# A change to a kernel

A Trainium2 kernel in raw Bass. Each change is traced through the code before it is run; then its result is given, and at the end why.

## The inputs

The reference program's inputs, by name, type and shape:

~~~text
x: float32 [8, 512, 512]
ctx_512: float32 [8, 64, 128]
L0_xattn_Wq: float32 [512, 512]
L0_xattn_Wkv_expand: float32 [1024, 128]
L0_xattn_Wout: float32 [512, 512]
L0_ffn_router_w: float32 [8, 512]
L0_ffn_wg: float32 [8, 512, 256]
L0_ffn_wu: float32 [8, 512, 256]
L0_ffn_wd: float32 [8, 256, 512]
L0_ffn_sg_w: float32 [512, 256]
L0_ffn_sg_b: float32 [256]
L0_ffn_su_w: float32 [512, 256]
L0_ffn_su_b: float32 [256]
L0_ffn_sd_w: float32 [256, 512]
L0_ffn_sd_b: float32 [512]
~~~

## The kernel

This version passes the check below. Parts that the changes do not touch are left out, as marked.

~~~python
import concourse.bass as bass
from concourse import mybir
from contextlib import ExitStack
F32 = mybir.dt.float32
F16 = mybir.dt.float16
I32 = mybir.dt.int32
U32 = mybir.dt.uint32
ALU = mybir.AluOpType
ACT = mybir.ActivationFunctionType
AX = mybir.AxisListType
P = 128
B, S, H = 8, 512, 512
NH, HD = 16, 32
SK, L = 64, 128
E, I = 8, 256
C = H // P
CI = I // P
PAIRS = NH // 2
HPC = P // HD
TPB = S // P
T = B * S // P
TOKENS = T * P
SLOTS = 2 * T + E - 1
VW = HD + 1
ROW = H + E
Y_RING = 4
ADD_BEHIND = 6
LAG = 6
ROUTE_AT = 10
HOT_AT = ROUTE_AT + 7
# ... lines 31 to 36 stand in the diff
GU = C * 2 * I
WE = GU + CI * H
PIECE = 512
PIECES = WE // PIECE
W_UP = 2.0 ** 14
X_UP = 2.0 ** 11
# ... lines 43 to 45 left out
XW = 1.0 / (X_UP * W_UP)
M_CTX, M_WK, M_WV, M_WQ, M_WO, M_GU, M_DOWN, M_BIAS, M_R = range(9)
N_MAG = 9
MAGS = N_MAG - M_WO
(S_K, S_V, S_EXP, S_X1, S_GU, S_HID, S_BASE, S_R, S_TMP, S_TMP2) = range(10)
N_SC = 10
def xattn_moe(nc, x, ctxT, wqT, wkT, wvT, woT, routerT, experts, shared, sh_b, sd_b, out):
    xn_dram = nc.dram_tensor("normed_tokens", [TOKENS, ROW], F32, kind="Internal").ap()
# ... lines 54 to 56 left out
    with stack:
        def sb(name, shape, dt=F32):
            return stack.enter_context(nc.sbuf_tensor(name, shape, dt))
        def sem(name):
            return stack.enter_context(nc.semaphore(name))
# ... lines 62 to 70 left out
        ctx_sb, wk_sb, wv_sb, wq_raw, wo_raw, sh_raw, r_raw = staged
        ctx_sb = ctx_sb.rearrange("p (b d k) -> p b d k", b=B, d=2)
        w_sh = sb("w_sh", [P, 2, WE], F16)
        w_q = sb("w_q", [P, 2, C * H], F16)
        w_o = sb("w_o", [P, 2, C * H], F16)
        w_r = sb("w_r", [P, 2, C * E], F16)
        sizes = (C * B * SK, B * PAIRS * HD, C * HPC * SK, PAIRS * 2 * VW)
        kv_store = sb("kv_store", [P, sum(sizes)])[:, :]
        k_all, v_all, k_bd, v_bd = [kv_store[:, sum(sizes[:n]):sum(sizes[:n + 1])].bitcast(F16) for n in range(4)]
        k_all = k_all.rearrange("p (v c k) -> p v c k", v=2, c=C)
        v_all = v_all.rearrange("p (v b r d) -> p v b r d", v=2, b=B, r=PAIRS)
        k_bd = k_bd.rearrange("p (v c h k) -> p v c h k", v=2, c=C, h=HPC)
        v_bd = v_bd.rearrange("p (v r h w) -> p v r h w", v=2, r=PAIRS, h=2)
        bd_flat = kv_store[:, sum(sizes[:2]):]
# ... lines 85 to 91 stand in the diff
        mag_max = sb("mag_max", [MAGS, 2])
        mag_diag = sb("mag_diag", [MAGS, 2, MAGS])
        ones_rows = sb("ones_rows", [MAGS, P])
        pow2 = sb("pow2", [P, N_MAG])
        inv2 = sb("inv2", [P, N_MAG])
        sc = sb("sc", [P, N_SC])
        emag = sb("emag", [P, 3])
        emax = sb("emax", [P, 3])
        epow = sb("epow", [P, E, 2])
        einv = sb("einv", [P, E, 2])
        esc = sb("esc", [P, E, 2])
        x_in = sb("x_in", [P, 4, ROW])
        xn1 = sb("xn1", [P, H])
        xn1T = sb("xn1T", [P, 2, C, P], F16)
        qT = sb("qT", [P, 2, C, P], F16)
        probs = sb("probs", [P, NH, SK])
        probsT = sb("probsT", [P, 2, PAIRS, P], F16)
        attn = sb("attn", [P, NH, HD])
        attnT = sb("attnT", [P, 2, C, P], F16)
        xy = sb("xy", [P, 2, H])
        x1, base = xy[:, 0, :], xy[:, 1, :]
        xn2 = sb("xn2", [P, 2, ROW])
        xn2T = sb("xn2T", [P, 2, C, P], F16)
# ... lines 115 to 121 stand in the diff
        stats = sb("stats", [P, 2, 6])
        moments = sb("moments", [P, 2, 2])
        rstd = sb("rstd", [P, 2, 3])
        recip = sb("recip", [P, NH])
        head_max = sb("head_max", [P, NH])
        logits = sb("logits", [P, T, E])
        TE = T * E
# ... lines 129 to 132 left out
        te = dict(t=T, e=E)
# ... lines 134 to 164 left out
        GATE_BANK, UP_BANK, DOWN_BANK, XG_BANK, RANK_BANK, HOT_BANK = (5, 7), (2, 3), (0, 1), (4, 6), 4, 6
# ... lines 166 to 169 left out
        y_w_terms = sb("y_w_terms", [P, E])
        psum = stack.enter_context(nc.psum_tensor("psum", [P, 8, 512], F32))
        def bank(n, k=1):
            return psum[:, n:n + k, :].rearrange("p n w -> p (n w)")
        def flat(t4):
            return t4.rearrange("p c q -> p (c q)")
        waits_met = sem("waits_met")
        ctx_in, wq_in, wo_in, wsh_in, bias_in = [sem(n) for n in ("ctx_in", "wq_in", "wo_in", "wsh_in", "bias_in")]
# ... lines 178 to 185 stand in the diff
            sem(n) for n in ("expert_in", "e_mags", "e_mags_stored", "e_mags_back", "e_chain", "e_scales_ready",
                             "piece_hi", "piece_split")]
        xa_loaded = [sem(f"xa_loaded{i}") for i in range(2)]
        xr_loaded = [sem(f"xr_loaded{i}") for i in range(2)]
        ln_chain = [sem("ln1_chain"), sem("ln2_chain")]
        ln_var = [sem("ln1_var"), sem("ln2_var")]
        ln_eps = [sem("ln1_eps"), sem("ln2_eps")]
        ln_pow = [sem("ln1_pow"), sem("ln2_pow")]
# ... lines 194 to 201 stand in the diff
            "attnT_mm", "attnT_hi", "attnT_ready", "proj_mm", "x1_ready", "x1b_ready")]
        xn2_ready, xn2T_mm, xn2T_hi, xn2T_ready, xT_stored, router_mm, logits_ready, logits_stored, base_stored = [
            sem(n) for n in ("xn2_ready", "xn2T_mm", "xn2T_hi", "xn2T_ready", "xT_stored", "router_mm",
                             "logits_ready", "logits_stored", "base_stored")]
        xn2_stored = [sem(f"xn2_stored{i}") for i in range(2)]
        route_const, route_chain, both_ready, rank_mm = [sem(n) for n in (
            "route_const", "route_chain", "both_ready", "rank_mm")]
        hot_ready, hot_used = sem("hot_ready"), sem("hot_used")
        gather_ready, add_ready, experts_ready, tables_ready = [sem(n) for n in (
            "gather_ready", "add_ready", "experts_ready", "tables_ready")]
        adds_ready, add_turn = sem("adds_ready"), sem("add_turn")
        y_added = [sem(f"y_added{i}") for i in range(2)]
        gathered = [sem(f"gathered{i}") for i in range(4)]
        shared_in = [sem(f"shared_in{i}") for i in range(4)]
        base_back = [sem(f"base_back{i}") for i in range(Y_RING)]
        y_stored = [sem(f"y_stored{i}") for i in range(Y_RING)]
# ... lines 218 to 223 stand in the diff
            return not isinstance(tile, int) or 0 <= tile < T
        def wait(eng, semaphore, value):
            if not isinstance(value, int) or value > 0:
                eng.wait_ge(semaphore, value)
        def plain(eng):
            eng.sem_inc(waits_met, 1)
# ... lines 230 to 268 left out
        def _(sp):
            def load_x(tile, j):
                wait(sp, xn1_ready, tile - 1)
                sp.dma_start(x_in[:, j % 2, 0:H], x[bass.ds(tile * P, P), :]).then_inc(xa_loaded[j % 2], 16)
            def load_again(tile, j):
                wait(sp, x1_ready, tile - 1)
                sp.dma_start(x_in[:, 2 + j % 2, 0:H], x[bass.ds(tile * P, P), :]).then_inc(xr_loaded[j % 2], 16)
            def load_expert(e):
                sp.dma_start(exp_raw[:, bass.ds(e * WE, WE)],
                             experts[:, bass.ds(e, 1), :].rearrange("p o w -> p (o w)")).then_inc(expert_in, 16)
            def through_dram(e):
                here = mag_dram[bass.ds(e * P * 3, P * 3)]
# ... lines 281 to 284 left out
            def step(b, j):
                tile = TPB * b + j
                t3, t5, t6 = tile - 3, tile - 5, tile - 6
                if live(tile + 1) and not (isinstance(b, int) and (b, j) == (0, 0)):
                    load_x(tile + 1, j + 1)
                if live(t3):
                    load_again(t3, j + 1)
# ... lines 292 to 305 stand in the diff
                if j == 0 and e is not None:
                    sp.wait_ge(expert_in, 16 * e)
                    load_expert(e)
                if live(t5):
# ... lines 310 to 315 stand in the diff
                if j == 3 and found(b) is not None:
                    through_dram(b)
            def load_shared(n):
                if n >= 4:
                    sp.wait_ge(up_mm, n - 3)
                else:
                    sp.wait_ge((q_mm, scores_mm, av_mm, av_mm)[n], T)
# ... lines 323 to 347 left out
            sp.dma_start(wo_raw, woT).then_inc(wo_in, 16)
            sp.dma_start(r_raw, routerT).then_inc(wsh_in, 16)
            sp.dma_start(sh_raw, shared).then_inc(wsh_in, 16)
# ... lines 351 to 376 left out
            def turn_hid(t):
                sp.wait_ge(parts_ready, t + 1)
                wait(sp, down_mm, T + t - 3)
                sp.dma_start_transpose(hidT[:, t % 4, :, :, :].rearrange("p v c q -> p (v c) q"),
                                       hid_parts[:, t % 2, :, :].rearrange("p v i -> p (v i)")
# ... lines 382 to 388 left out
                    turn_hid(t)
                if t >= 4:
                    pass_turn(t - 1)
# ... lines 392 to 408 stand in the diff
            def inv_std(which, tile):
                pool.wait_ge(ln_var[which], tile + 1)
                wait(pool, (xn1_ready, xn2_ready)[which], tile)
                plain(pool)
                pool.tensor_scalar(rstd[:, which, 0:1], moments[:, which, 1:2], EPS, None, ALU.add).then_inc(ln_eps[which], 1)
                pool.wait_ge(ln_eps[which], tile + 1)
                pool.tensor_tensor(rstd[:, which, 1:2], rstd[:, which, 0:1], minus_half[:, :],
                                   ALU.pow).then_inc(ln_pow[which], 1)
                pool.wait_ge(ln_pow[which], tile + 1)
                plain(pool)
                pool.tensor_scalar(rstd[:, which, 2:3], moments[:, which, 0:1], -1.0, rstd[:, which, 1:2],
                                   ALU.mult, ALU.mult).then_inc(ln_rstd[which], 1)
            def low_piece(e, k):
                pool.wait_ge(piece_hi, 2 * (e * PIECES + k + 1))
# ... lines 423 to 428 stand in the diff
                    plain(pool)
                    pool.tensor_copy(k_bd[rows, :, :, h, :], k_all[rows, :, :, bass.ds(b * SK, SK)]).then_inc(k_bd_ready, 1)
                    pool.wait_ge(k_bd_ready, HPC * b + h + 1)
            def batch_values(b):
                for h in range(2):
                    rows = slice(SK * h, SK * h + SK)
                    plain(pool)
                    pool.tensor_copy(v_bd[rows, :, :, h, 0:HD],
                                     v_all[rows, :, bass.ds(b, 1), :, :].rearrange("p v o r d -> p v (o r) d")
                                     ).then_inc(v_bd_ready, 1)
# ... lines 439 to 445 stand in the diff
                if j == 3 and live(t3):
                    wait(pool, av_mm, t3)
                    if isinstance(t3, int) and t3 == 0:
# ... lines 449 to 454 stand in the diff
                    wait(pool, scores_mm, t2 + 1)
# ... lines 456 to 461 stand in the diff
                if live(t4):
                    inv_std(1, t4)
                    pool.wait_ge(x1_ready, t4 + 1)
                    wait(pool, base_stored, 16 * t4)
                    if isinstance(t4, int) and t4 == 0:
                        pool.wait_ge(bias_in, 32)
# ... lines 468 to 473 stand in the diff
            with pool.Fori(2, B) as b:
                for j in range(TPB):
                    step(b, j)
# ... lines 477 to 484 left out
            pool.affine_select(out=tri, in_=tri, compare_op=ALU.is_ge, fill=0.0, base=-1,
# ... lines 486 to 500 left out
            pool.wait_ge(logits_stored, 16 * T)
            def gather(t):
                wait(pool, y_w_ready, t - 3)
# ... lines 504 to 506 left out
            def add(t):
                pool.wait_ge(y_ready, T + t + 1)
                wait(pool, y_added[t % 2], 16 * (t // 2))
                if t in (1, 2):
                    pool.wait_ge(y_added[(t - 1) % 2], 16 * ((t + 1) // 2))
                wait(pool, add_turn, t - 2)
# ... lines 513 to 527 left out
        def _(act):
            def copy(dst, src, scale, done):
                act.activation(dst, src, ACT.Copy, scale=scale).then_inc(done, 1)
            def first_weights():
                act.wait_ge(scales_ready, 1)
                act.wait_ge(k_mm, 1)
                copy(k_all[:, 0, :, :].rearrange("p c k -> p (c k)"), bank(0, 4), sc[:, S_K:S_K + 1], k_hi)
                copy(w_q[:, 0, :], wq_raw, sc[:, S_TMP:S_TMP + 1], wq_hi)
                for b in (0, 4):
                    act.wait_ge(v_mm, b + 4)
                    for h in range(2):
                        copy(*value_parts(0, b, h), sc[SK * h:SK * h + SK, S_V:S_V + 1], v_hi)
            def more_weights():
# ... lines 541 to 550 stand in the diff
                act.wait_ge(e_scales_ready, e + 1)
                wait(act, piece_split, e * PIECES + k)
                plain(act)
                copy(split_piece(e, 0, k), raw_piece(e, k), esc_now, piece_hi)
                copy(piece[:, :], raw_piece(e, k), esc_now, piece_hi)
            def step(b, j):
# ... lines 557 to 565 stand in the diff
                    act.activation(xn2[:, (j + 1) % 2, 0:H], x1, ACT.Identity, bias=rstd[:, 1, 2:3],
                                   scale=rstd[:, 1, 1:2]).then_inc(xn2_ready, 1)
# ... lines 568 to 573 stand in the diff
                if live(t3):
                    for n in range(2):
                        act.wait_ge(probsT_mm, 2 * t3 + n + 1)
                        copy(probsT_flat[:, 4 * P * n:4 * P * n + 4 * P], bank(n), P_UP, probsT_hi)
                if live(t5):
                    act.wait_ge(xn2T_mm, t5 + 1)
                    wait(act, xT_stored, 16 * t5)
                    copy(flat(xn2T[:, 0, :, :]), bank(6), X_UP, xn2T_hi)
# ... lines 582 to 589 stand in the diff
                                   scale=rstd[:, 0, 1:2]).then_inc(xn1_ready, 1)
                if pieces:
                    high_piece(e, pieces[0])
                entry_amid(tile, entry)
                if live(t2):
                    act.wait_ge(shifted, t2 + 1)
                    act.activation(probs[:, :, :], probs[:, :, :], ACT.Exp, scale=sc[:, S_EXP:S_EXP + 1]).then_inc(probs_ready, 1)
                if len(pieces) > 1:
                    high_piece(e, pieces[1])
                if isinstance(b, int) and (b, j) == (0, 0):
                    first_weights()
            def entry(n):
# ... lines 602 to 611 left out
                if elive(m):
                    wait(act, hid_ready, m)
                    if tm is None:
# ... lines 615 to 620 left out
                        wait(act, down_mm, m - 1)
# ... lines 622 to 630 left out
        def _(dve):
# ... lines 632 to 636 left out
            def magnitude(col, src):
                dve.tensor_reduce(mags[:, col:col + 1], src, AX.X, ALU.max, apply_absolute_value=True).then_inc(mags_ready, 1)
# ... lines 639 to 650 left out
            def col(table, n):
                return table[:, n:n + 1]
            def low(dst, src, scale, high, done):
                dve.scalar_tensor_tensor(dst, src, scale, high, ALU.mult, ALU.subtract).then_inc(done, 1)
            def first_weights():
# ... lines 656 to 667 left out
                dve.tensor_scalar(col(sc, S_EXP), col(sc, S_EXP), col(pow2, M_WQ), None, ALU.mult).then_inc(scales_ready, 1)
# ... lines 669 to 671 left out
                for n, b in enumerate((0, 4)):
                    for h in range(2):
                        dve.wait_ge(v_hi, 2 * n + h + 1)
                        dst, src = value_parts(1, b, h)
                        low(dst, src, sc[SK * h:SK * h + SK, S_V:S_V + 1], value_parts(0, b, h)[0], v_split)
                    if n == 0:
                        dve.wait_ge(wq_hi, 1)
                        low(w_q[:, 1, :], wq_raw, col(sc, S_TMP), w_q[:, 0, :], wq_split)
            def more_scales():
# ... lines 681 to 692 left out
                link(dve.tensor_scalar(col(sc, S_GU), col(pow2, M_GU), XW, None, ALU.mult))
                link(dve.tensor_scalar(col(sc, S_R), col(pow2, M_R), XW, None, ALU.mult))
                link(dve.tensor_scalar(col(sc, S_TMP2), col(pow2, M_BIAS), 2.0, None, ALU.mult))
                link(dve.scalar_tensor_tensor(col(sc, S_TMP2), col(pow2, M_GU), 2.0 ** 10, col(sc, S_TMP2),
                                              ALU.mult, ALU.add))
                g, inv_g = col(sc, S_BASE), col(sc, S_HID)
                link(dve.tensor_scalar(g.bitcast(I32), col(sc, S_TMP2).bitcast(I32), 0x7F800000, None, ALU.bitwise_and))
                link(dve.tensor_scalar(inv_g.bitcast(I32), g.bitcast(I32), -1.0, float(0x7F000000), ALU.mult, ALU.add))
                link(dve.tensor_scalar(inv_g, inv_g, inv_g, 2.0 ** 13, ALU.mult, ALU.mult))
                link(dve.tensor_scalar(inv_g, inv_g, col(sc, S_GU), None, ALU.mult))
                link(dve.tensor_scalar(sh_bias[:, CI:2 * CI], sh_bias[:, CI:2 * CI], col(inv2, M_GU), X_UP * W_UP,
                                       ALU.mult, ALU.mult))
# ... lines 705 to 722 stand in the diff
            def expert_magnitudes(e, n):
                if n == 0:
                    dve.wait_ge(expert_in, 16 * (e + 1))
                    wait(dve, e_mags_stored, 16 * e)
                start, size = ((0, GU // 2), (GU // 2, GU // 2), (GU, WE - GU))[n]
                plain(dve)
                dve.tensor_reduce(emag[:, n:n + 1], exp_raw[:, bass.ds(e * WE + start, size)], AX.X, ALU.max,
                                  apply_absolute_value=True).then_inc(e_mags, 1)
            def expert_scales(e):
                steps = [0]
                def after(ins):
                    steps[0] += 1
                    ins.then_inc(e_chain, 1)
                    dve.wait_ge(e_chain, 5 * e + steps[0])
                dve.wait_ge(e_mags_back, 16 * (e + 1))
# ... lines 738 to 744 stand in the diff
                after(dve.tensor_scalar(i2.bitcast(I32), p2.bitcast(I32), -1.0, float(0x7F000000), ALU.mult, ALU.add))
                dve.tensor_scalar(esc[:, bass.ds(e, 1), :].rearrange("p o n -> p (o n)"), i2, W_UP, None, ALU.mult
# ... lines 747 to 764 stand in the diff
                                      ALU.subtract).then_inc(attnT_ready, 1)
                if live(t3):
                    for n in range(2):
# ... lines 768 to 776 stand in the diff
                entry_amid(tile, entry)
                if live(t2):
# ... lines 779 to 789 stand in the diff
                                      ALU.subtract).then_inc(shifted, 1)
                if live(t4):
                    dve.wait_ge(proj_mm, t4 + 1)
                    dve.wait_ge(xr_loaded[j % 2], 16 * (TPB // 2 * b + j // 2 - 1))
                    wait(dve, x1b_ready, t4)
                    wait(dve, xn2_ready, t4)
                    dve.scalar_tensor_tensor(x1, bank(4), col(sc, S_X1), x_in[:, 2 + j % 2, 0:H], ALU.mult,
                                             ALU.add).then_inc(x1_ready, 1)
                    dve.wait_ge(x1_ready, t4 + 1)
                    stage_stats(1, x1, t4)
                if live(t3):
# ... lines 801 to 806 stand in the diff
                                      recip[:, :].rearrange("p (n q) -> p n q", n=2)[:, :, :, None].to_broadcast(
                                          [P, 2, NH // 2, HD]), ALU.mult).then_inc(attn_ready, 1)
                if j == 0 and found(b - 1) is not None:
                    expert_scales(b - 1)
                if isinstance(b, int) and (b, j) == (0, 0):
# ... lines 812 to 819 stand in the diff
                ins.then_inc(route_chain, 1)
                dve.wait_ge(route_chain, route_links[0])
            def by_te(a):
# ... lines 823 to 825 left out
            def over_e(a):
                return a[:, :, None].to_broadcast([P, T, E])
            def over_slots(a):
                return a[:, None, :].to_broadcast([P, SLOTS, E])
# ... lines 830 to 840 left out
            def route_first():
                dve.wait_ge(logits_ready, T)
# ... lines 843 to 877 left out
            def route_hot(quad):
                if quad == 0:
                    dve.wait_ge(xT_stored, 16 * T)
                wait(dve, hot_used, quad - 1)
# ... lines 882 to 951 left out
            def entry(n):
# ... lines 953 to 961 left out
                if tm is not None:
# ... lines 963 to 965 left out
                    wait(dve, y_w_ready, tm)
# ... lines 967 to 971 left out
                if elive(m):
                    dve.wait_ge(silu_ready, m + 1)
                    dve.wait_ge(up_mm, m + 1)
                    if tm is None:
                        wait(dve, hidT_ready, m)
                        up = psum[:, UP_BANK[m % 2], 0:I]
                        for o in range(CI):
                            here = slice(o * P, (o + 1) * P)
                            ins = dve.scalar_tensor_tensor(hid[:, here], up[:, here], sh_bias[:, CI + o:CI + o + 1],
# ... lines 981 to 984 left out
                    else:
                        if tm == 0:
                            dve.wait_ge(hidT_ready, m)
                        wait(dve, parts_ready, tm)
# ... lines 989 to 1006 left out
            dve.wait_ge(const_ready, 2)
            over_tiles(dve, step, entry)
        @block.tensor
        def _(pe):
            def transposes(dst, src, n, done):
                for c in range(n):
                    last = pe.transpose(dst[:, c * P:(c + 1) * P], src[:, c * P:(c + 1) * P], ident[:, :])
                last.then_inc(done, 1)
            PASSES = ((0, 0), (0, 1), (1, 0))
            def product(dst, lhsT, rhs, n, done=None):
                for c in range(n):
                    for a, z in PASSES:
                        last = pe.matmul(dst, lhsT(a, c), rhs(z, c), start=(c == 0 and a == z == 0),
                                         stop=(c == n - 1 and a == 1))
                if done is not None:
                    last.then_inc(done, 1)
            def chunks(t4):
                return lambda v, c: t4[:, v, c, :]
            def columns(w, width, first=0):
                return lambda v, c: w[:, v, first + c * width:first + (c + 1) * width]
            def spread_magnitudes(a, z):
                n = z - a
                pe.wait_ge(mags_ready, z)
                pe.transpose(psum[0:n, 6, 0:P], mags[:, a:z], ident[:, :]).then_inc(mags_turned, 1)
# ... lines 1031 to 1036 left out
            def first_products():
                pe.wait_ge(ctx_in, 4 * 16)
                for c in range(C):
                    last = pe.matmul(psum[:, c, :].rearrange("p (b k) -> p b k", b=B), wk_sb[:, c * P:(c + 1) * P],
                                     ctx_sb[:, :, 0, :], start=True, stop=True)
                last.then_inc(k_mm, 1)
                spread_magnitudes(0, M_WO)
                pe.wait_ge(scales_ready, 1)
                for b in range(4):
                    values(b)
                pe.wait_ge(k_split, 1)
# ... lines 1048 to 1054 stand in the diff
                        for a, z in PASSES:
                            last = pe.matmul(dst[:, o * P:(o + 1) * P], weights(a, c, o), xT[:, z, c, :],
                                             start=(c == 0 and a == z == 0), stop=(c == C - 1 and a == 1))
# ... lines 1058 to 1070 stand in the diff
                    pe.wait_ge(attn_ready, t4 + 1)
                    wait(pe, x1_ready, t4)
                    transposes(bank(4), attn_flat, C, attnT_mm)
                if live(t3):
                    pe.wait_ge(probs_ready, t3 + 1)
                    wait(pe, attn_ready, t3)
                    for n in range(2):
                        transposes(bank(n), probs_flat[:, 4 * P * n:4 * P * n + 4 * P], PAIRS // 2, probsT_mm)
                if live(t5):
                    pe.wait_ge(xn2_ready, t5 + 1)
                    wait(pe, logits_ready, t5)
                    transposes(bank(6), xn2[:, (j + 1) % 2, :], C, xn2T_mm)
                if live(t1):
                    pe.wait_ge(xn1_ready, t1 + 1)
                    wait(pe, xn1T_ready, t1)
                    transposes(bank(7), xn1[:, :], C, xn1T_mm)
                entry_amid(tile, entry)
                if live(t2):
                    pe.wait_ge(qT_ready, t2 + 1)
                    if isinstance(t2, int) and t2 == 0:
                        pe.wait_ge(v_split, 4)
                    wait(pe, shifted, t2)
                    if j == 2:
                        pe.wait_ge(k_bd_ready, HPC * (b + 1))
                    for c in range(C):
# ... lines 1096 to 1107 stand in the diff
                    if j == 3:
                        pe.wait_ge(v_bd_ready, 2 * (b + 1))
                    for r in range(PAIRS):
                        dst = psum[:, r // 4, (r % 4) * 2 * VW:(r % 4 + 1) * 2 * VW]
                        for a, z in PASSES:
# ... lines 1113 to 1123 stand in the diff
                pe.wait_ge(both_ready, 1)
                pe.wait_ge(route_const, 3)
                pe.wait_ge(x1_ready, T)
                pe.matmul(psum[:, RANK_BANK, 0:TE], tri, both, start=True, stop=True)
                pe.matmul(psum[:, RANK_BANK, TE:2 * TE], ones_pp, both, start=True, stop=True).then_inc(rank_mm, 1)
            def hot(quad):
                half, n = quad // (QUADS // 2), quad % 2
                pe.wait_ge(hot_ready, 16 * (quad + 1))
                for k in range(2):
                    for i in range(4):
                        last = pe.matmul(psum[:, HOT_BANK, half * SLOTS:(half + 1) * SLOTS], hot_lo[:, n, k, i, :],
                                         hot_hi[n][:, k, i, :], start=(quad % (QUADS // 2) == k == i == 0),
                                         stop=(quad % (QUADS // 2) == QUADS // 2 - 1 and (k, i) == (1, 3)))
                last.then_inc(hot_used, 1)
# ... lines 1138 to 1142 left out
            def entry(n):
# ... lines 1144 to 1149 left out
                if t is not None:
                    pe.wait_ge(gathered[t % 4], 16 * (t // 4 + 1))
                    wait(pe, xgT_ready, t - 1)
                    transposes(bank(XG_BANK[t % 2]), x_in[:, t % 4, :], C, xg_mm)
                if elive(m):
# ... lines 1155 to 1161 stand in the diff
                        turned(bank(UP_BANK[m % 2]), xgT[m % 4],
                               lambda v, c, o: w_sh[:, v, c * 2 * I + I + o * P:c * 2 * I + I + (o + 1) * P], CI, up_mm)
                    else:
                        pe.wait_ge(xgT_ready, tm + 1)
                        e = expert_now[tm % 4]
                        product(bank(GU_BANK[m % 2]), chunks(xgT[m % 4]),
                                lambda v, c: expert_part(e, v, c * 2 * I, 2 * I), C, up_mm)
                k = down_at(n)
                if k is not None:
# ... lines 1171 to 1175 left out
                    wait(pe, y_ready, k - 1)
# ... lines 1177 to 1184 left out
                if t is not None:
                    if t == 0:
                        pe.wait_ge(experts_ready, 1)
                        pe.wait_ge(piece_split, E * PIECES)
# ... lines 1189 to 1222 left out
~~~

## The check

Each version is built for the chip and then run in the instruction-level simulator with its race detector on. The run must end, and the outputs must be finite and agree with the reference within bounds. A version can fail by a data race, a semaphore race, a deadlock, NaN or inf, wrong values, a read of memory that it has not written, or a refusal by the build. The simulator fills memory that was never written with NaN and refuses most reads of bytes that still belong to an earlier tile.

## Change 1, to the kernel above

~~~diff
--- before.py
+++ after.py
@@ -31,6 +31,7 @@
 ENTRIES = T + SLOTS
 EPS = 1e-5
 BIG = 3.4e38
+MASKED = -3.0e38
 FAR = 8192.0
 TINY = 2.0 ** -50
 SCALE = float(HD) ** -0.5
@@ -85,7 +86,8 @@
         ident = sb("ident", [P, P])
         sh_bias = sb("sh_bias", [P, 4])
         sd_bias = sb("sd_bias", [P, H])
-        mask = sb("mask", [P, SK])
+        ident16 = sb("ident16", [P, P], mybir.dt.bfloat16)
+        too_late = sb("too_late", [P, SK], mybir.dt.bfloat16)
         minus_half = sb("minus_half", [P, 1])
         mags = sb("mags", [P, N_MAG])
         maxima = sb("maxima", [P, N_MAG])
@@ -115,7 +117,8 @@
         silu_g = sb("silu_g", [P, I])
         hid = sb("hid", [P, I])
         hidT = sb("hidT", [P, 4, 2, CI, P], F16)
-        hid_parts = sb("hid_parts", [P, 2, 2, I], F16)
+        xn2T_f = sb("xn2T_f", [P, H])
+        hid_parts = xn2T_f[:, :].bitcast(F16).rearrange("p (r v i) -> p r v i", r=2, v=2)
         tabs = sb("tabs", [P, 4 * SLOTS])
         piece = sb("piece", [P, PIECE])
         mag_rows = sb("mag_rows", [P, P * 3])
@@ -178,8 +181,7 @@
         const_made, const_ready, kv_zeroed = sem("const_made"), sem("const_ready"), sem("kv_zeroed")
         mags_ready, mags_turned, diag_ready, mags_spread, scale_chain, scales_ready = [sem(n) for n in (
             "mags_ready", "mags_turned", "diag_ready", "mags_spread", "scale_chain", "scales_ready")]
-        wq_hi, wq_split, wo_hi, wo_split, wsh_hi, wsh_split = [sem(n) for n in (
-            "wq_hi", "wq_split", "wo_hi", "wo_split", "wsh_hi", "wsh_split")]
+        wq_hi, wq_split, wo_split, wsh_split = [sem(n) for n in ("wq_hi", "wq_split", "wo_split", "wsh_split")]
         k_mm, k_hi, k_split, v_mm, v_hi, v_split, k_bd_ready, v_bd_ready = [sem(n) for n in (
             "k_mm", "k_hi", "k_split", "v_mm", "v_hi", "v_split", "k_bd_ready", "v_bd_ready")]
         expert_in, e_mags, e_mags_stored, e_mags_back, e_chain, e_scales_ready, piece_hi, piece_split = [
@@ -194,8 +196,7 @@
         ln_rstd = [sem("ln1_rstd"), sem("ln2_rstd")]
         xn1_ready, xn1T_mm, xn1T_hi, xn1T_ready, q_mm, qT_hi, qT_ready = [sem(n) for n in (
             "xn1_ready", "xn1T_mm", "xn1T_hi", "xn1T_ready", "q_mm", "qT_hi", "qT_ready")]
-        scores_mm, masked, max_ready, shifted, probs_ready = [sem(n) for n in (
-            "scores_mm", "masked", "max_ready", "shifted", "probs_ready")]
+        scores_mm, max_ready, shifted, probs_ready = [sem(n) for n in ("scores_mm", "max_ready", "shifted", "probs_ready")]
         probsT_mm, probsT_hi, probsT_ready, av_mm, recip_ready, attn_ready = [sem(n) for n in (
             "probsT_mm", "probsT_hi", "probsT_ready", "av_mm", "recip_ready", "attn_ready")]
         attnT_mm, attnT_hi, attnT_ready, proj_mm, x1_ready, x1b_ready = [sem(n) for n in (
@@ -218,6 +219,8 @@
         xg_mm, xgT_hi, xgT_ready, gate_mm, up_mm, silu_ready, hid_ready, hidT_hi, hidT_ready = [
             sem(n) for n in ("xg_mm", "xgT_hi", "xgT_ready", "gate_mm", "up_mm", "silu_ready", "hid_ready", "hidT_hi", "hidT_ready")]
         parts_hi, parts_ready, hid_turned = sem("parts_hi"), sem("parts_ready"), [sem(f"hid_turned{i}") for i in range(4)]
+        wo_scaled, wsh_scaled = sem("wo_scaled"), sem("wsh_scaled")
+        hot_at_ready = sem("hot_at_ready")
         down_mm, y_w_made, y_w_ready, y_ready = [sem(n) for n in (
             "down_mm", "y_w_made", "y_w_ready", "y_ready")]
         def live(tile):
@@ -292,14 +295,10 @@
                 if live(t5):
                     sp.wait_ge(x1b_ready, t5 + 1)
                     sp.dma_start(out[bass.ds(t5 * P, P), :], base).then_inc(base_stored, 16)
-                if live(t6):
-                    sp.wait_ge(logits_ready, t6 + 1)
-                    sp.dma_start(xn_dram[bass.ds(t6 * P, P), H:ROW],
-                                 logits[:, bass.ds(t6, 1), :].rearrange("p o e -> p (o e)")).then_inc(logits_stored, 16)
                 e = found(b + 1)
                 if j == 0 and isinstance(b, int) and b == 2:
-                    sp.wait_ge(wsh_split, 3)
-                    sp.wait_ge(wo_split, 1)
+                    sp.wait_ge(wsh_split, 7)
+                    sp.wait_ge(wo_split, 4)
                     sp.wait_ge(wq_split, 1)
                     sp.wait_ge(k_split, 1)
                     sp.wait_ge(v_split, 4)
@@ -310,6 +309,11 @@
                     sp.wait_ge(xn2_ready, t5 + 1)
                     sp.dma_start(xn_dram[bass.ds(t5 * P, P), 0:H], xn2[:, (j + 1) % 2, 0:H]
                                  ).then_inc(xn2_stored[(j + 1) % 2], 16)
+                if live(t6):
+                    sp.wait_ge(logits_ready, t6 + 1)
+                    sp.dma_start(xn_dram[bass.ds(t6 * P, P), H:ROW],
+                                 logits[:, bass.ds(t6, 1), :].rearrange("p o e -> p (o e)")).then_inc(logits_stored, 16)
+                if live(t5):
                     sp.wait_ge(xn2T_ready, t5 + 1)
                     sp.dma_start(xT_dram[bass.ds(t5 * P, P), :], xn2T[:, :, :, :].rearrange("p v c q -> p (v c q)")
                                  ).then_inc(xT_stored, 16)
@@ -392,17 +396,19 @@
         @block.gpsimd
         def _(pool):
             pool.memset(ident[:, :], 0.0).then_inc(const_made, 1)
-            pool.memset(mask[:, :], BIG).then_inc(const_made, 1)
+            pool.memset(too_late[:, :], 0.0).then_inc(const_made, 1)
             pool.memset(minus_half[:, :], -0.5).then_inc(const_made, 1)
             pool.wait_ge(const_made, 3)
             pool.affine_select(out=ident[:, :], in_=ident[:, :], compare_op=ALU.not_equal, fill=1.0, base=0,
                                pattern=[[-1, P]], channel_multiplier=1).then_inc(const_ready, 1)
-            pool.affine_select(out=mask[:, :], in_=mask[:, :], compare_op=ALU.is_ge, fill=-BIG, base=0,
+            pool.wait_ge(const_ready, 1)
+            pool.tensor_copy(ident16[:, :], ident[:, :]).then_inc(const_ready, 1)
+            pool.affine_select(out=too_late[:, :], in_=too_late[:, :], compare_op=ALU.is_ge, fill=MASKED, base=0,
                                pattern=[[-1, SK]], channel_multiplier=1).then_inc(const_ready, 1)
             pool.memset(ones_rows[:, :], 1.0).then_inc(const_ready, 1)
             pool.memset(bd_flat, 0.0).then_inc(kv_zeroed, 1)
             pool.wait_ge(kv_zeroed, 1)
-            pool.wait_ge(const_ready, 3)
+            pool.wait_ge(const_ready, 4)
             for h in range(2):
                 pool.memset(v_bd[SK * h:SK * h + SK, 0, :, h, HD:VW], 1.0).then_inc(kv_zeroed, 1)
             pool.wait_ge(kv_zeroed, 3)
@@ -423,6 +429,20 @@
                 plain(pool)
                 pool.tensor_tensor(split_piece(e, 1, k), piece[:, :], split_piece(e, 0, k),
                                    ALU.subtract).then_inc(piece_split, 1)
+            def low_weights(dst, scaled, start, size, done):
+                pool.tensor_tensor(dst[:, 1, start:start + size], scaled[:, start:start + size],
+                                   dst[:, 0, start:start + size], ALU.subtract).then_inc(done, 1)
+            def more_weights(tile):
+                if tile in (2, 3):
+                    pool.wait_ge(wo_scaled, 2)
+                    for k in range(2 * tile - 4, 2 * tile - 2):
+                        low_weights(w_o, wo_raw, k * PIECE, PIECE, wo_split)
+                if tile == 4:
+                    pool.wait_ge(wsh_scaled, 6)
+                    low_weights(w_r, r_raw, 0, C * E, wsh_split)
+                if tile in (5, 6, 7):
+                    for k in range(2 * tile - 10, 2 * tile - 8):
+                        low_weights(w_sh, sh_raw, k * PIECE, PIECE, wsh_split)
             def batch_keys(b):
                 for h in range(HPC):
                     rows = slice(HD * h, HD * h + HD)
@@ -439,7 +459,7 @@
                     pool.wait_ge(v_bd_ready, 2 * b + h + 1)
             def step(b, j):
                 tile = TPB * b + j
-                t2, t3, t4 = [tile - n for n in range(2, 5)]
+                t2, t3, t4, t5 = [tile - n for n in range(2, 6)]
                 e, pieces = pieces_at(b, j)
                 if live(tile):
                     inv_std(0, tile)
@@ -449,6 +469,13 @@
                         pool.wait_ge(v_split, 4)
                     pool.wait_ge(ln_rstd[0], tile + 1)
                     batch_values(b)
+                if live(t5):
+                    pool.wait_ge(xn2T_hi, 2 * (t5 + 1))
+                    if j == 3:
+                        wait(pool, v_bd_ready, 2 * (b + 1) if live(t3) else 0)
+                    plain(pool)
+                    pool.tensor_tensor(flat(xn2T[:, 1, :, :]), xn2T_f[:, :], flat(xn2T[:, 0, :, :]),
+                                       ALU.subtract).then_inc(xn2T_ready, 1)
                 if pieces:
                     low_piece(e, pieces[0])
                 if j == 1 and live(t2 + 1):
@@ -456,6 +483,8 @@
                     if isinstance(b, int) and b == 0:
                         pool.wait_ge(k_split, 1)
                     pool.wait_ge(ln_rstd[0], tile + 1)
+                    if live(t5):
+                        pool.wait_ge(xn2T_ready, t5 + 1)
                     if pieces:
                         pool.wait_ge(piece_split, e * PIECES + pieces[0] + 1)
                     batch_keys(b)
@@ -468,6 +497,8 @@
                     pool.tensor_tensor(base, x1, sd_bias[:, :], ALU.add).then_inc(x1b_ready, 1)
                 if len(pieces) > 1:
                     low_piece(e, pieces[1])
+                if isinstance(tile, int):
+                    more_weights(tile)
             for b in range(2):
                 for j in range(TPB):
                     step(b, j)
@@ -541,10 +572,15 @@
                 act.wait_ge(wo_in, 16)
                 act.wait_ge(wsh_in, 32)
                 act.wait_ge(scales_ready, 2)
-                copy(w_o[:, 0, :], wo_raw, inv2[:, M_WO:M_WO + 1], wo_hi)
-                copy(w_sh[:, 0, 0:GU], sh_raw[:, 0:GU], inv2[:, M_GU:M_GU + 1], wsh_hi)
-                copy(w_sh[:, 0, GU:WE], sh_raw[:, GU:WE], inv2[:, M_DOWN:M_DOWN + 1], wsh_hi)
-                copy(w_r[:, 0, :], r_raw, inv2[:, M_R:M_R + 1], wsh_hi)
+                copy(w_o[:, 0, :], wo_raw, inv2[:, M_WO:M_WO + 1], wo_scaled)
+                copy(wo_raw, wo_raw, inv2[:, M_WO:M_WO + 1], wo_scaled)
+            def shared_weights():
+                copy(w_r[:, 0, :], r_raw, inv2[:, M_R:M_R + 1], wsh_scaled)
+                copy(r_raw, r_raw, inv2[:, M_R:M_R + 1], wsh_scaled)
+                copy(w_sh[:, 0, 0:GU], sh_raw[:, 0:GU], inv2[:, M_GU:M_GU + 1], wsh_scaled)
+                copy(sh_raw[:, 0:GU], sh_raw[:, 0:GU], inv2[:, M_GU:M_GU + 1], wsh_scaled)
+                copy(w_sh[:, 0, GU:WE], sh_raw[:, GU:WE], inv2[:, M_DOWN:M_DOWN + 1], wsh_scaled)
+                copy(sh_raw[:, GU:WE], sh_raw[:, GU:WE], inv2[:, M_DOWN:M_DOWN + 1], wsh_scaled)
             def high_piece(e, k):
                 which = 0 if k < GU // PIECE else 1
                 esc_now = esc[:, bass.ds(e, 1), which]
@@ -557,9 +593,6 @@
                 tile = TPB * b + j
                 t1, t2, t3, t4, t5, t6 = [tile - n for n in range(1, 7)]
                 e, pieces = pieces_at(b, j)
-                if live(t6):
-                    act.wait_ge(router_mm, t6 + 1)
-                    copy(logits[:, bass.ds(t6, 1), :], psum[:, 6, 0:E], sc[:, S_R:S_R + 1], logits_ready)
                 if live(t5):
                     act.wait_ge(ln_rstd[1], t5 + 1)
                     wait(act, xn2_stored[(j + 1) % 2], 16 * (TPB // 2 * b + (j - 5) // 2))
@@ -568,6 +601,9 @@
                 if live(t2):
                     act.wait_ge(q_mm, t2 + 1)
                     copy(flat(qT[:, 0, :, :]), bank(5), Q_DOWN, qT_hi)
+                if live(t6):
+                    act.wait_ge(router_mm, t6 + 1)
+                    copy(logits[:, bass.ds(t6, 1), :], psum[:, 6, 0:E], sc[:, S_R:S_R + 1], logits_ready)
                 if live(t4):
                     act.wait_ge(attnT_mm, t4 + 1)
                     copy(flat(attnT[:, 0, :, :]), bank(4), 1.0, attnT_hi)
@@ -582,8 +618,13 @@
                 if live(t1):
                     act.wait_ge(xn1T_mm, t1 + 1)
                     copy(flat(xn1T[:, 0, :, :]), bank(7), X_UP, xn1T_hi)
+                if live(t5):
+                    wait(act, xn2T_ready, t5)
+                    copy(xn2T_f[:, :], bank(6), X_UP, xn2T_hi)
                 if isinstance(b, int) and (b, j) == (0, 2):
                     more_weights()
+                if isinstance(b, int) and (b, j) == (0, 3):
+                    shared_weights()
                 if live(tile):
                     act.wait_ge(ln_rstd[0], tile + 1)
                     act.activation(xn1[:, :], x_in[:, j % 2, 0:H], ACT.Identity, bias=rstd[:, 0, 2:3],
@@ -705,18 +746,10 @@
                 link(dve.tensor_scalar(g, g, g, 2.0 ** -13 / W_UP, ALU.mult, ALU.mult))
                 link(dve.tensor_scalar(g, g, col(pow2, M_DOWN), None, ALU.mult))
                 dve.tensor_scalar(inv2[:, M_WO:N_MAG], inv2[:, M_WO:N_MAG], W_UP, None, ALU.mult).then_inc(scales_ready, 1)
-            def more_weights():
-                dve.wait_ge(scales_ready, 2)
-                dve.wait_ge(wo_hi, 1)
-                low(w_o[:, 1, :], wo_raw, col(inv2, M_WO), w_o[:, 0, :], wo_split)
-            def shared_weights():
-                dve.wait_ge(wsh_hi, 3)
-                low(w_sh[:, 1, 0:GU], sh_raw[:, 0:GU], col(inv2, M_GU), w_sh[:, 0, 0:GU], wsh_split)
-                low(w_sh[:, 1, GU:WE], sh_raw[:, GU:WE], col(inv2, M_DOWN), w_sh[:, 0, GU:WE], wsh_split)
-                low(w_r[:, 1, :], r_raw, col(inv2, M_R), w_r[:, 0, :], wsh_split)
             def stage_stats(which, src, tile):
                 wait(dve, ln_rstd[which], tile)
                 dve.bn_stats(stats[:, which, :], src).then_inc(ln_chain[which], 1)
+            def join_stats(which, tile):
                 dve.wait_ge(ln_chain[which], tile + 1)
                 plain(dve)
                 dve.bn_aggr(moments[:, which, :], stats[:, which, :]).then_inc(ln_var[which], 1)
@@ -738,7 +771,7 @@
                 plain(dve)
                 after(dve.tensor_reduce(emax[:, :], mag_rows[:, 0:3 * P].rearrange("p (q n) -> p n q", q=P), AX.X, ALU.max))
                 after(dve.tensor_scalar(emax[:, 1:3], emax[:, 1:3], TINY, None, ALU.max))
-                after(dve.tensor_tensor(emax[:, 1:2], emax[:, 0:1], emax[:, 1:2], ALU.max))
+                after(dve.tensor_scalar(emax[:, 1:2], emax[:, 1:2], emax[:, 0:1], None, ALU.max))
                 p2 = epow[:, bass.ds(e, 1), :].rearrange("p o n -> p (o n)")
                 i2 = einv[:, bass.ds(e, 1), :].rearrange("p o n -> p (o n)")
                 after(dve.tensor_scalar(p2.bitcast(I32), emax[:, 1:3].bitcast(I32), 0x7F800000, None, ALU.bitwise_and))
@@ -747,18 +780,18 @@
                                   ).then_inc(e_scales_ready, 1)
             def step(b, j):
                 tile = TPB * b + j
-                t1, t2, t3, t4, t5 = [tile - n for n in range(1, 6)]
+                t1, t2, t3, t4 = [tile - n for n in range(1, 5)]
                 e = found(b)
                 if live(tile):
                     dve.wait_ge(xa_loaded[j % 2], 16 * (TPB // 2 * b + j // 2 + 1))
                     stage_stats(0, x_in[:, j % 2, 0:H], tile)
                 if e is not None and j in ((1, 2, 3) if isinstance(b, int) and b == 0 else (0, 2, 3)):
                     expert_magnitudes(e, max(0, j - 1))
+                if live(tile):
+                    join_stats(0, tile)
                 if live(t2):
                     dve.wait_ge(qT_hi, t2 + 1)
                     low(flat(qT[:, 1, :, :]), bank(5), Q_DOWN, flat(qT[:, 0, :, :]), qT_ready)
-                if isinstance(b, int) and (b, j) == (0, 2):
-                    more_weights()
                 if live(t4):
                     dve.wait_ge(attnT_hi, t4 + 1)
                     dve.tensor_tensor(flat(attnT[:, 1, :, :]), bank(4), flat(attnT[:, 0, :, :]),
@@ -768,9 +801,6 @@
                         dve.wait_ge(probsT_hi, 2 * t3 + n + 1)
                         low(probsT_flat[:, 8 * P + 4 * P * n:8 * P + 4 * P * n + 4 * P], bank(n), P_UP,
                             probsT_flat[:, 4 * P * n:4 * P * n + 4 * P], probsT_ready)
-                if live(t5):
-                    dve.wait_ge(xn2T_hi, t5 + 1)
-                    low(flat(xn2T[:, 1, :, :]), bank(6), X_UP, flat(xn2T[:, 0, :, :]), xn2T_ready)
                 if live(t1):
                     dve.wait_ge(xn1T_hi, t1 + 1)
                     low(flat(xn1T[:, 1, :, :]), bank(7), X_UP, flat(xn1T[:, 0, :, :]), xn1T_ready)
@@ -779,11 +809,6 @@
                     dve.wait_ge(scores_mm, t2 + 1)
                     wait(dve, probsT_mm, 2 * t2)
                     scores = bank(2, 2).rearrange("p (h k) -> p h k", k=SK)
-                    if j == 2:
-                        dve.tensor_tensor(probs[:, :, :], scores, mask[:, None, :].to_broadcast([P, NH, SK]),
-                                          ALU.min).then_inc(masked, 1)
-                        dve.wait_ge(masked, b + 1)
-                        scores = probs[:, :, :]
                     dve.tensor_reduce(head_max[:, :], scores, AX.X, ALU.max).then_inc(max_ready, 1)
                     dve.wait_ge(max_ready, t2 + 1)
                     dve.tensor_tensor(probs[:, :, :], scores, head_max[:, :, None].to_broadcast([P, NH, SK]),
@@ -801,6 +826,9 @@
                     dve.wait_ge(av_mm, t3 + 1)
                     av = psum[:, 0:2, 0:4 * 2 * VW].rearrange("p n (q w) -> p n q w", w=VW)
                     dve.reciprocal(recip[:, :].rearrange("p (n q) -> p n q", n=2), av[:, :, :, HD]).then_inc(recip_ready, 1)
+                if live(t4):
+                    join_stats(1, t4)
+                if live(t3):
                     dve.wait_ge(recip_ready, t3 + 1)
                     wait(dve, attnT_mm, t3)
                     dve.tensor_tensor(attn[:, :, :].rearrange("p (n q) d -> p n q d", n=2), av[:, :, :, 0:HD],
@@ -812,8 +840,6 @@
                     first_weights()
                 if isinstance(b, int) and (b, j) == (0, 1):
                     more_scales()
-                if isinstance(b, int) and (b, j) == (0, 2):
-                    shared_weights()
             route_links = [0]
             def then(ins):
                 route_links[0] += 1
@@ -1048,7 +1074,7 @@
                 for b in range(4, B):
                     values(b)
                 pe.wait_ge(v_split, 2)
-            pe.wait_ge(const_ready, 3)
+            pe.wait_ge(const_ready, 4)
             def turned(dst, xT, weights, n, done):
                 for o in range(n):
                     for c in range(C):
@@ -1058,13 +1084,18 @@
                 last.then_inc(done, 1)
             def step(b, j):
                 tile = TPB * b + j
-                t1, t2, t3, t4, t5 = [tile - n for n in range(1, 6)]
+                t1, t2, t3, t4, t5, t6 = [tile - n for n in range(1, 7)]
                 if live(t2):
                     pe.wait_ge(xn1T_ready, t2 + 1)
                     wait(pe, qT_ready, t2)
                     if isinstance(t2, int) and t2 == 0:
                         pe.wait_ge(wq_split, 1)
                     turned(bank(5), xn1T, lambda v, c, o: w_q[:, v, c * H + o * P:c * H + (o + 1) * P], C, q_mm)
+                if live(t6):
+                    pe.wait_ge(xn2T_ready, t6 + 1)
+                    if isinstance(t6, int) and t6 == 0:
+                        pe.wait_ge(wsh_split, 1)
+                    product(psum[:, 6, 0:E], chunks(xn2T), columns(w_r, E), C, router_mm)
                 if isinstance(b, int) and (b, j) == (0, 2):
                     spread_magnitudes(M_WO, N_MAG)
                 if live(t4):
@@ -1096,12 +1127,15 @@
                         dst = psum[:, 2 + c // 2, (c % 2) * 2 * P:(c % 2) * 2 * P + 2 * P]
                         for a, z in PASSES:
                             last = pe.matmul(dst, qT[:, a, c, :], k_bd[:, z, c, :, :].rearrange("p h k -> p (h k)"),
-                                             start=(a == z == 0), stop=(a == 1))
+                                             start=(a == z == 0), stop=(a == 1 and j != 2))
+                        if j == 2:
+                            last = pe.matmul(dst.rearrange("p (h k) -> p h k", k=SK), ident16[:, :],
+                                             too_late[:, None, :].to_broadcast([P, HPC, SK]), start=False, stop=True)
                     last.then_inc(scores_mm, 1)
                 if live(t4):
                     pe.wait_ge(attnT_ready, t4 + 1)
                     if isinstance(t4, int) and t4 == 0:
-                        pe.wait_ge(wo_split, 1)
+                        pe.wait_ge(wo_split, 4)
                     product(bank(4), chunks(attnT), columns(w_o, H), C, proj_mm)
                 if live(t3):
                     pe.wait_ge(probsT_ready, 2 * (t3 + 1))
@@ -1113,11 +1147,6 @@
                             last = pe.matmul(dst, probsT[:, a, r, :], v_bd[:, z, r, :, :].rearrange("p h w -> p (h w)"),
                                              start=(a == z == 0), stop=(a == 1))
                     last.then_inc(av_mm, 1)
-                if live(t5):
-                    pe.wait_ge(xn2T_ready, t5 + 1)
-                    if isinstance(t5, int) and t5 == 0:
-                        pe.wait_ge(wsh_split, 3)
-                    product(psum[:, 6, 0:E], chunks(xn2T), columns(w_r, E), C, router_mm)
                 if isinstance(b, int) and (b, j) == (0, 0):
                     first_products()
             def rank():
@@ -1155,7 +1184,7 @@
                     wait(pe, hid_ready, m - 1)
                     if tm is None:
                         if m == 0:
-                            pe.wait_ge(wsh_split, 3)
+                            pe.wait_ge(wsh_split, 7)
                         pe.wait_ge(shared_in[m % 4], 16 * (m // 4 + 1))
                         turned(bank(GATE_BANK[m % 2]), xgT[m % 4],
                                lambda v, c, o: w_sh[:, v, c * 2 * I + o * P:c * 2 * I + (o + 1) * P], CI, gate_mm)
~~~

### Trace

1. The hunks in order.
- Constants and buffers: `MASKED`; `mask` goes; `ident16` and `too_late` (bf16) arrive; `hid_parts` becomes a view of the new `xn2T_f` [P, 512] fp32.
- Semaphores: `wo_hi`, `wsh_hi`, `masked` go; `wo_scaled`, `wsh_scaled`, `hot_at_ready` come.
- SP: waits become `wsh_split` 7 and `wo_split` 4; the logits store moves after the `xn2` store.
- Pool: constants, `const_ready` 4; new `low_weights`/`more_weights`; the low half of `xn2T`.
- ACT: in-place scaling of the raw weights; the logits copy moves later; a second bank 6 copy.
- DVE: weight splits, the `xn2T` split and mask go; `stage_stats` is cut in two; one `emax` op changes form.
- PE: router moves from t5 to t6; the mask becomes a matmul; waits change.

2. Sizes. `hid_parts` needs 2·2·256 = 1024 fp16, or 2048 B; `xn2T_f` holds 512·4 = 2048 B. Net SBUF growth is 256 + 128 − 256 = 128 B per partition. The total cannot be formed from the printed lines. The semaphore count is unchanged; `hot_at_ready` has no printed use, and an idle semaphore affects nothing here.

3. Constants. `const_ready` counts ident 1, `ident16` 2 (after `pool.wait_ge(const_ready, 1)`), `too_late` 3, `ones_rows` 4. The copy runs after the select that it reads; `too_late` was zeroed under `const_made` 3. PE's `pe.wait_ge(const_ready, 4)` stands before its steps and covers all four. DVE still waits for 2; it needed the mask there before and no longer reads it, and `ident` is ready at 1.

4. Does the mask matmul compute the old mask? `affine_select` keeps 0 where p − k ≥ 0 and fills −3e38 elsewhere, the same triangle as before. The identity product adds `too_late[q, k]`. −3e38 lies inside the bf16 range and 0·(−3e38) is finite, so no NaN arises. Column k = 0 is never masked, so the row maximum is an ordinary score, and the shifted value near −3e38 goes through Exp as the old −3.4e38 did.

5. Does accumulation survive? Two c groups share a bank (`2 + c // 2`), and the Trainium skill on PSUM says a first matmul clears the written bits of the entire bank in its quadrants. The mask matmul stands inside the c loop, so c = 0 runs three passes plus mask before c = 1 starts. With `start=False` it finds its own 256 columns set and adds. `stop=(a == 1 and j != 2)` hands the stop to the mask at j = 2. The output, [P, 4, 64], is 256 columns and the operands are both bf16. j = 2 gives t2 = 4b, the tile that was masked before.

6. Bank 6 cycle. In step `tile`, PE transposes t5 after `wait(pe, logits_ready, t5)`. ACT copies bank 6 twice, each raising `xn2T_hi`, so the pool's `2 * (t5 + 1)` means both copies are done. Next step the router waits `xn2T_ready, t6 + 1`, raised by the pool after that wait, so PE writes bank 6 after ACT's reads. ACT's logits copy waits `router_mm`; the following transpose waits that copy. Tile 0: transpose at step 5, router at step 6, logits at step 6, then tile 1's transpose needs `logits_ready` 1. No overlap.

7. `xn2T` and `xn2T_f` reuse. ACT's high half for t5 waits `xT_stored` 16·t5, and earlier in its queue waited for `router_mm` t6+1, so these two readers of the previous tile are finished. The second copy has `wait(act, xn2T_ready, t5)`, so the pool has read the previous `xn2T_f`. The pool writes the low half only after these copies. The router's `xn2T` therefore holds both halves of one tile.

8. Could `hid_parts` be written while the pool still reads `xn2T_f`? The parts belong to the routed branch. `route_hot` waits `xT_stored` 16·T, SP raises that after `xn2T_ready` T, and routed entries follow `gathered`. The ACT lines are left out, but its routed input comes through `up_mm`, which waits on `xgT_ready`. The alias is ordered.

9. Weights. `w_o` is 2048 columns, four pieces at pool tiles 2 and 3: `wo_split` reaches 4, as PE at t4 = 0 (step 4) and SP expect. `w_r` is the first `wsh_split` increment, at tile 4, before the router at step 6. `WE` = 2048 + 1024 = 3072, six pieces at tiles 5 to 7: total 7. SP's wait at b = 2 is step 8. All six ACT copies raise `wsh_scaled`, and the pool waits 6 before any of its seven subtractions.

10. Is in-place scaling on ACT safe against the copy before it, which reads the same raw bytes? The Trainium skill gives ScalarE a strict FIFO queue, but no wait or drain stands between the two copies, and this is write-after-read: the second instruction reads an element before overwriting it, likely later in the same pipe than the first one's read, which the skill does not say is enough. DVE's earlier magnitude reads precede `scales_ready` 2. Scaled minus high equals the old fused result because the multiplier is the same fp32 column.

11. Pool neighbours. The fp32 − fp16 → fp16 form is elementwise on SBUF, with no PSUM operand. The skill warns that the Q7 cores are not ordered across consecutive Pool instructions; `low_weights` writes are disjoint and each core reads its own partitions. `batch_keys` follows `xn2T_ready`, and `batch_values` completes under `v_bd_ready`.

12. Deadlock at step 8, a middle trip. Pool: `inv_std(0, 8)`, then `xn2T` for tile 3, needing ACT's copies. Those need PE's transpose of 3, which needs `logits_ready` 3 from this step's router for tile 2, which needs the pool's step 7. ACT reaches the copies before it waits for `ln_rstd[0]` of tile 8. Pool then needs `ln_var[1]` for tile 4, raised after DVE's `recip` for tile 5, needing `av_mm` 6; PE reaches it without any later pool event. SP's wait for `wsh_split` 7 needs pool step 7, whose `base_stored` 48 came from SP step 7. No cycle.

13. `join_stats(0)` now stands behind `expert_magnitudes`. Its `expert_in` 16·(e+1) comes from SP a batch earlier, and `e_mags_stored` from the previous batch. Each `ln_chain` wait follows its `bn_stats`. The `emax` change keeps one `after` per op, so `e_chain` remains five per expert; the [P, 1] scalar is read after a semaphore wait.

14. The tail: pool now needs t5 = T − 1, at tile 36, and PE needs t6. The drain lines are left out for pool and PE; `LAG = 6` and ACT's old t6 work match six drain steps, but the pool's count is not printed. In the drain, the j = 3 wait takes 0 when t3 is dead.

15. No printed line fails. The riskiest access is `xn2T_f` on bank 6, closed by `pool.wait_ge(xn2T_hi, 2 * (t5 + 1))` and the router's `xn2T_ready` wait. The remaining doubts are the unwaited copies of step 10, the unseen pool drain, which would be a hang, and the SBUF total. The forecast is a pass.

Verdict before the run: it passes the check (chance of passing: 76 in 100).

### Result

The version passed the check.

## Why change 1 passed

A near version failed with a data race:

~~~text
PsumBankConflict: PSUM bank conflict (core 0): PE WRITE(psum) and the earlier Activation READ(psum) both use PSUM bank 2, partitions 0-31, and nothing orders them: the earlier instruction is Activation instruction #439 and engine PE is only synchronized with Activation instructions through #438.
Prior Instruction I-3637 : ACT Activation wait:S[router_mm]>=29 out=[dt.float32@logits_set+224:[[256, 128], [1, 8]]] in=[dt.float32@psum_set+1024:[[4096, 128], [1, 8]], 0, dt.float32@sc_set+7:[[10, 128], [1, 1]], 0] func=ActivationFunctionType.Copy  update:S[logits_ready]++1
[cut]
~~~

From that version to this one:

~~~diff
--- before.py
+++ after.py
@@ -604,5 +604,5 @@
                 if live(t6):
                     act.wait_ge(router_mm, t6 + 1)
-                    copy(logits[:, bass.ds(t6, 1), :], psum[:, 2, 0:E], sc[:, S_R:S_R + 1], logits_ready)
+                    copy(logits[:, bass.ds(t6, 1), :], psum[:, 6, 0:E], sc[:, S_R:S_R + 1], logits_ready)
                 if live(t4):
                     act.wait_ge(attnT_mm, t4 + 1)
@@ -1094,8 +1094,7 @@
                 if live(t6):
                     pe.wait_ge(xn2T_ready, t6 + 1)
-                    wait(pe, shifted, t3 + 1 if live(t3) else T)
                     if isinstance(t6, int) and t6 == 0:
                         pe.wait_ge(wsh_split, 1)
-                    product(psum[:, 2, 0:E], chunks(xn2T), columns(w_r, E), C, router_mm)
+                    product(psum[:, 6, 0:E], chunks(xn2T), columns(w_r, E), C, router_mm)
                 if isinstance(b, int) and (b, j) == (0, 2):
                     spread_magnitudes(M_WO, N_MAG)
@@ -1111,5 +1110,5 @@
                 if live(t5):
                     pe.wait_ge(xn2_ready, t5 + 1)
-                    wait(pe, xn2T_ready, t5)
+                    wait(pe, logits_ready, t5)
                     transposes(bank(6), xn2[:, (j + 1) % 2, :], C, xn2T_mm)
                 if live(t1):
@@ -1123,5 +1122,4 @@
                         pe.wait_ge(v_split, 4)
                     wait(pe, shifted, t2)
-                    wait(pe, logits_ready, t6 + 1 if live(t6) else 0)
                     if j == 2:
                         pe.wait_ge(k_bd_ready, HPC * (b + 1))
~~~

The easiest place to break is the router's move to t6, which leaves its product in PSUM until ACT's copy while PE runs on. Here `product(psum[:, 6, 0:E], ...)` uses bank 6, and `wait(pe, logits_ready, t5)` stands before `transposes(bank(6), ...)` and before `entry_amid`. The shared-phase banks are 5 and 7, 2 and 3, 0 and 1, so none is bank 6. `xg` and `hot` do use it, but only behind routing, which needs every logit.

The near version put the router in bank 2. The blamed ACT read waits `router_mm` 29, so t6 = 28 and the step is 34. There t2 = 32 is dead, so `wait(pe, logits_ready, t6 + 1 if live(t6) else 0)`, inside `if live(t2)`, never runs. PE's `xn2_ready` wait of 30 likely covers ACT #438, the normalisation; the logits copy #439 follows it. The PE write is likely the shared up product in `UP_BANK[0]`, bank 2, issued by `entry_amid`; the message does not name it.

In this version the wait at step 34 asks for `logits_ready` 29, exactly that copy. The rule comes from the message and from the Trainium skill's PSUM page: two engines on one bank and quadrant must be ordered.

On a chip. No chip run of this version is shown, and a pass in the simulator leaves that open.

The trace in hindsight. The forecast was right. Step 6 decided it, with the `logits_ready` wait before the next transpose on bank 6. Step 6 covered only the router, transpose and copy cycle; it did not test `spread_magnitudes`, `XG_BANK` or `HOT_BANK`, which also use bank 6, nor the shared entries of the tail. The pass settles the SBUF total of step 2 and, for the simulator, the unseen pool drain of step 14. Step 8 rested on left-out ACT lines, step 10 on left-out magnitude reads and an argument about the pipe, and step 14 on the left-out drain.

To carry over. When a PSUM result is moved to a later step of a software pipeline, check every other user of its bank in the drain steps, and check that the ordering wait is not inside a `live` block that is already dead there.
